# A change to a kernel

A Trainium2 kernel in Tile for eight cores. Each change is traced through the code before it is run; then its result is given, and at the end why.

## The inputs

From the reference program:

~~~python
kernel_name = 'mk_early_fusion_d1_tok_img1024_r4_171921'
~~~

The reference program's inputs, by name, type and shape, before any split over the cores:

~~~text
x: bfloat16 [16, 3, 112, 112]
txt: bfloat16 [16, 77, 256]
L0_tok_W: bfloat16 [256, 768]
L0_tok_b: bfloat16 [256]
L0_attn_W_attn: bfloat16 [3072, 256]
L0_attn_b_attn: bfloat16 [3072]
L0_attn_W_proj: bfloat16 [256, 1024]
L0_attn_b_proj: bfloat16 [256]
L0_ffn_in_proj_w: bfloat16 [4, 768, 256]
L0_ffn_in_proj_b: bfloat16 [4, 768]
L0_ffn_out_proj_w: bfloat16 [4, 256, 256]
L0_ffn_out_proj_b: bfloat16 [4, 256]
L0_ffn_ln1_w: bfloat16 [4, 256]
L0_ffn_ln1_b: bfloat16 [4, 256]
L0_ffn_lin1_w: bfloat16 [4, 1024, 256]
L0_ffn_lin1_b: bfloat16 [4, 1024]
L0_ffn_lin2_w: bfloat16 [4, 256, 1024]
L0_ffn_lin2_b: bfloat16 [4, 256]
L0_ffn_ln2_w: bfloat16 [4, 256]
L0_ffn_ln2_b: bfloat16 [4, 256]
L0_ffn_gate_w: bfloat16 [4, 256]
L0_ffn_gate_b: bfloat16 [4]
~~~

## The kernel

This version passes the check below. Parts that the changes do not touch are left out, as marked.

~~~python
from concourse import mybir
import concourse.bass as bass
BF = mybir.dt.bfloat16
F32 = mybir.dt.float32
U32 = mybir.dt.uint32
ACT = mybir.ActivationFunctionType
OP = mybir.AluOpType
ET = mybir.EngineType
T = 126
EPS = 1e-5
GROUP = [list(range(8))]
PAIRS = ("core_a", "core_b")
ALL8 = PAIRS + ("hbm",)
def input_shard_spec():
    return {
        "x": (ALL8, None, None, None),
        "txt": (ALL8, None, None),
        "L0_attn_W_proj": (None, ALL8),
        "L0_ffn_in_proj_w": (PAIRS, "hbm", None),
        "L0_ffn_out_proj_w": (PAIRS, None, "hbm"),
        "L0_ffn_lin1_w": (PAIRS, "hbm", None),
        "L0_ffn_lin2_w": (PAIRS, None, "hbm"),
    }
class Event:
    def __init__(self, t=None):
        self.t = t
def O(**c):
    return ("op", list(c.items()), False)
def N(**c):
    return ("op", list(c.items()), True)
class Cost(float):
    cols = None
def pe(cols, n=1, dyn=0):
    c = Cost(max(cols / 1950.0, n * 0.03, dyn * 0.107))
    c.cols = cols
    return c
class Proc:
    def __init__(self, gen, prio, t):
        self.gen, self.prio, self.ready, self.pend, self.eng, self.req = gen, prio, t, t, None, None
class Sched:
    def __init__(self, banks, filler):
        self.t = {e: 0.0 for e in "PAVG"}
        self.t["P"] = 0.8
        self.filler = filler
        self.recent = []
        self.free = [0.0] * banks
        self.procs = []
    def add(self, gen, prio=0, t=0.0):
        p = Proc(gen, prio, t)
        self.procs.append(p)
        self.step(p, None)
# ... lines 52 to 71 left out
    def start(self, p):
        r = p.req
        if r[0] == "wait":
            return None if r[1].t is None else (max(p.ready, r[1].t), 0, None)
        if r[0] == "bank":
# ... lines 77 to 83 left out
        return best
    def run(self):
        while self.procs:
            cand = [(self.start(p), p) for p in self.procs]
            cand = [(s, p) for s, p in cand if s is not None]
            assert cand, "nothing can run"
            lo = min(s[0] for s, _ in cand)
            s, p = min((x for x in cand if x[0][0] <= lo + 0.06), key=lambda x: (x[1].prio, x[0][0]))
            r = p.req
            if r[0] == "wait":
                p.ready = s[0]
                self.step(p, None)
            elif r[0] == "bank":
                p.ready = max(p.ready, self.free[r[1] - 1])
                del self.free[:r[1]]
                self.step(p, None)
            else:
                if s[2] == "P":
                    while s[0] - self.t["P"] > 0.3:
                        self.recent = [x for x in self.recent if x[0] > self.t["P"] - 3.4]
                        if sum(x[1] for x in self.recent) < 4400:
                            self.filler()
                            self.recent.append((self.t["P"], 512))
                            self.t["P"] += 0.27
                        else:
                            self.t["P"] += 0.1
                    c = getattr(s[1], "cols", None)
                    self.recent.append((s[0], s[1] * 1200 if c is None else c))
                end = s[0] + s[1]
                self.t[s[2]] = end
                p.eng = s[2]
                if r[2]:
                    p.pend = max(p.pend, end)
                else:
                    p.ready = end
                self.step(p, s[2])
class K:
    def __init__(self, tc, ins, outs):
        self.tc, self.nc, self.ins, self.out = tc, tc.nc, ins, outs[0]
    def loads(self):
        nc, sb, ins = self.nc, self.sb, self.ins
        sp, ac = nc.sync.dma_start, nc.scalar.dma_start
        self.xA = xA = sb.tile([42, 16, 112], BF, name="xA")
        sp(out=xA[:], in_=ins["x"].rearrange("b c (g p) w -> (b c g) p w", p=16))
        self.wtok = wtok = sb.tile([128, 2, 768], BF, name="wtok")
        ac(out=wtok[:], in_=ins["L0_tok_W"].rearrange("(c p) k -> p c k", p=128))
        self.raw = raw = sb.tile([128, 16, 256], BF, name="raw")
        wv = ins["L0_attn_W_attn"].rearrange("(s m p) d -> p s m d", s=3, p=128)
        rv = raw[:].rearrange("p (s m) d -> p s m d", s=2)
        rows = self.rows1
        self.txt = txt = sb.tile([77, 2, 256], BF, name="txt")
        sp(out=txt[:], in_=ins["txt"].rearrange("b t d -> t b d"))
        sp(out=rows[0:1, 0:256], in_=ins["L0_tok_b"].rearrange("(a d) -> a d", a=1))
        sp(out=rv[:, 0, 0:2, :], in_=wv[:, 0, 0:2, :])
        ac(out=rv[:, 1, 0:2, :], in_=wv[:, 1, 0:2, :])
        sp(out=self.bt[0:16], in_=ins["L0_attn_b_attn"].rearrange("(m p) -> m p", p=128)[0:16])
        sp(out=rv[:, 0, 2:8, :], in_=wv[:, 0, 2:8, :])
        ac(out=rv[:, 1, 2:8, :], in_=wv[:, 1, 2:8, :])
        sa = sb.tile([128, 4, 128], BF, name="sh_a")
        sp(out=sa[:, 2:4, :], in_=ins["L0_attn_W_proj"].rearrange("(o p) d -> p o d", p=128))
        pid = nc.sync.partition_id()
        sp(out=sa[:, 0:2, :].rearrange("p k d -> p (k d)"), in_=ins["L0_attn_W_attn"][bass.ds(pid * 128 + 2048, 128), :])
        sp(out=rows[0:1, 512:1536], in_=ins["L0_attn_b_attn"].rearrange("(a d) -> a d", a=1)[:, 2048:3072])
        si = sb.tile([128, 8, 128], BF, name="sh_i")
        sp(out=si[:, 0:6, :].rearrange("p (o k) d -> p o (k d)", k=2),
           in_=ins["L0_ffn_in_proj_w"].rearrange("e (o p) d -> p (e o) d", p=128))
        sp(out=si[:, 6:8, :], in_=ins["L0_ffn_out_proj_w"].rearrange("e (o p) d -> p (e o) d", p=128))
        s1 = sb.tile([128, 8, 128], BF, name="sh_1")
        sp(out=s1[:].rearrange("p (o k) d -> p o (k d)", k=2),
           in_=ins["L0_ffn_lin1_w"].rearrange("e (o p) d -> p (e o) d", p=128))
        s2 = sb.tile([128, 8, 128], BF, name="sh_2")
        sp(out=s2[:].rearrange("p (o k) d -> p o (k d)", k=4),
           in_=ins["L0_ffn_lin2_w"].rearrange("e (o p) d -> p (e o) d", p=128))
        self.sh = [sa, si, s1, s2]
        sp(out=rows[0:1, 256:512], in_=ins["L0_attn_b_proj"].rearrange("(a d) -> a d", a=1))
        self.gw = gw = sb.tile([4, 256], BF, name="gw")
        sp(out=gw[:], in_=ins["L0_ffn_gate_w"][:, :])
        self.gb = gb = sb.tile([1, 4], BF, name="gb")
        sp(out=gb[:], in_=ins["L0_ffn_gate_b"].rearrange("(a e) -> a e", a=1))
        er = self.erows
        for i, n in ((0, "L0_ffn_out_proj_b"), (1, "L0_ffn_lin2_b"), (3, "L0_ffn_ln2_b"), (4, "L0_ffn_ln2_w")):
            sp(out=er[i:i + 1, :], in_=ins[n].rearrange("e (a d) -> a e d", a=1))
        ib = ins["L0_ffn_in_proj_b"]
        sp(out=er[2:3, :].rearrange("a (e d) -> a e d", e=4), in_=ib.rearrange("e (m d) -> m e d", m=3)[2:3])
        tb = self.etab
        sp(out=tb[0:2], in_=ib.rearrange("e (m p) -> m e p", p=128)[0:2])
        sp(out=tb[8:16], in_=ins["L0_ffn_lin1_b"].rearrange("e (m p) -> m e p", p=128))
        sp(out=tb[16:18], in_=ins["L0_ffn_ln1_w"].rearrange("e (m p) -> m e p", p=128))
        sp(out=tb[18:20], in_=ins["L0_ffn_ln1_b"].rearrange("e (m p) -> m e p", p=128))
    def consts(self):
        nc, sb = self.nc, self.sb
        g, v = nc.gpsimd, nc.vector
        def tile(shape, dt, name):
            t = sb.tile(shape, dt, name=name)
            setattr(self, name, t)
            return t
        def sel(t, pattern, op, fill, base, cm):
            g.affine_select(out=t, in_=t, pattern=pattern, compare_op=op, fill=fill, base=base, channel_multiplier=cm)
# ... lines 182 to 204 left out
        colf = tile([128, 1], F32, "colf")
# ... lines 206 to 224 left out
        cz = tile([T, T], F32, "cz")
# ... lines 226 to 232 left out
        tmp = sb.tile([128, 4, 2], F32, name="partmp")
# ... lines 234 to 246 left out
        tile([T, 96], F32, "rz")
        tile([T, 8], F32, "es")
        tile([128, 2, 2, T], BF, "x2T")
        tile([128, 2, 2, T], BF, "hT")
        tile([128, 8, 2, 2, T], BF, "qk_")
        tile([128, 2, 2, 147], BF, "xT")
        tile([128, 6, 256], BF, "wT")
        tile([128, 4, 1024], BF, "wa")
        tile([128, 8, 512], BF, "wa2")
        tile([128, 8], F32, "gT")
        tile([1, 4], F32, "gbf")
    def mm(self, shape=(128, 512), dt=F32):
        return self.ps.tile(list(shape), dt, name="mm", tag="mm")
    def cp(self, e, out, in_):
        if e == "A":
            self.nc.scalar.copy(out=out, in_=in_)
        elif e == "V":
            self.nc.vector.tensor_copy(out=out, in_=in_)
        else:
            self.nc.gpsimd.tensor_copy(out=out, in_=in_)
    def mul(self, *a, **k):
        self.nc.tensor.matmul(*a, **k)
    def tr(self, out, in_):
        n = in_.partition_size()
        self.nc.tensor.transpose(out, in_, self.idb[0:n, 0:n])
    def sel(self, r, n):
        return self.idb[:, r:r + n].unsqueeze(2).to_broadcast([128, n, T])
    def wblock(self, blocks, out, ev):
        n = len(blocks)
        yield ("bank", 1)
        pt = self.mm((128, 1024), BF)
        for i in range(0, n, 4):
            yield O(P=pe(128, 1) * min(4, n - i))
            for j in range(i, min(n, i + 4)):
                self.tr(pt[:, j * 128:j * 128 + 128], blocks[j])
        e = yield O(V=0.6 * n / 8, A=0.9 * n / 8)
        self.cp(e, out, pt[:, 0:n * 128])
        yield ("free", 1)
        yield ("set", ev)
    def share(self, idx, order, name):
# ... lines 287 to 289 left out
        every = self.wa2 if name == "a" else self.sb.tile([128, 8, n], BF, name=f"w_{name}")
        if name != "a":
            setattr(self, "w" + name, every[:].rearrange("p r f -> p (r f)"))
        yield ("wait", self.dma["s" + name])
        mine = sh[:].rearrange("p a b -> p (a b)")
        yield from self.wblock([sh[:, b, :] for b in order], mine, Event())
# ... lines 296 to 299 left out
        if name == "a":
            yield ("wait", self.dma["wa"])
            yield ("set", self.ev["wv"])
    def image(self):
        nc, sb = self.nc, self.sb
        yield ("wait", self.dma["x"])
        xB = sb.tile([42, 2, 7, 128], BF, name="xB")
        for h in range(2):
# ... lines 308 to 321 left out
        for n in ("wtA", "wtB"):
            yield ("wait", self.ev[n])
        yield ("bank", 1)
        ph = self.mm((98, 256))
        yield O(P=pe(7 * 256))
# ... lines 327 to 330 left out
        xn = sb.tile([98, 256], BF, name="xni")
        yield from self.norm(ph[:], xn[:])
        yield N(A=0.28)
        self.hi = sb.tile([98, 256], BF, name="hi")
# ... lines 335 to 337 left out
        pt = self.mm((128, 2, 98), BF)
        yield O(P=0.12)
# ... lines 340 to 345 left out
    def text(self):
        nc, sb, w = self.nc, self.sb, self.work
        yield ("wait", self.dma["txt"])
        mv = w.tile([77, 2, 2], F32, name="mvt", bufs=1)
        for b in range(2):
            st = w.tile([T, 6], F32, name="st")
# ... lines 352 to 355 left out
        rs = w.tile([77, 2], F32, name="rst", bufs=1)
        yield O(A=0.19)
        nc.scalar.activation(out=rs[:], in_=mv[:, :, 1], func=ACT.Ln, bias=self.eps[0:77, :])
        yield O(A=0.1)
        nc.scalar.activation(out=rs[:], in_=rs[:], func=ACT.Exp, scale=-0.5)
        xn = sb.tile([77, 2, 256], BF, name="xnt")
        yield ("bank", 1)
        pt = self.mm((128, 2, 2, 78), BF)
# ... lines 364 to 374 left out
    def stats(self, src, cost=0.34):
        nc, w = self.nc, self.work
        n = src.partition_size()
        st = w.tile([T, 6], F32, name="st")
        yield O(V=cost)
        nc.vector.bn_stats(out=st[0:n], in_=src)
        mv = w.tile([T, 2], F32, name="mv")
        yield O(V=0.08)
        nc.vector.bn_aggr(out=mv[0:n], in_=st[0:n])
        rs = w.tile([T, 1], F32, name="rs")
        yield O(A=0.19)
        nc.scalar.activation(out=rs[0:n], in_=mv[0:n, 1:2], func=ACT.Ln, bias=self.eps[0:n, :])
        yield O(A=0.1)
        nc.scalar.activation(out=rs[0:n], in_=rs[0:n], func=ACT.Exp, scale=-0.5)
        return mv[0:n], rs[0:n]
    def norm(self, src, dst):
        mv, rs = yield from self.stats(src)
        yield O(V=0.45)
        self.nc.vector.tensor_scalar(out=dst, in0=src, scalar1=mv[:, 0:1], scalar2=rs, op0=OP.subtract, op1=OP.mult)
    def tables(self):
        nc = self.nc
        yield ("wait", self.dma["g"])
        yield ("bank", 1)
        pg = self.mm((128, 8), BF)
        yield O(P=0.1)
        for k in range(2):
            self.tr(pg[:, k * 4:k * 4 + 4], self.gw[:, k * 128:k * 128 + 128])
        yield O(V=0.08)
        nc.vector.tensor_copy(out=self.gT[:], in_=pg[:])
        yield ("free", 1)
        yield O(V=0.08)
        nc.vector.tensor_copy(out=self.gbf[:], in_=self.gb[:])
    def qk(self, c):
        nc = self.nc
        for n in ("hT", "tT", f"wa{c // 2}"):
            yield ("wait", self.ev[n])
        yield ("bank", 1)
        pq = self.mm((128, 2, 2 * T))
        for i in range(2):
            biased = i == 0 or c == 0
            yield O(P=pe(252 * (2 + biased)))
            if biased:
                self.mul(pq[:, i, :], lhsT=self.bt[:], rhs=self.idb[:, i * 8 + c:i * 8 + c + 1].to_broadcast([128, 2 * T]),
                         start=True, stop=False)
            for k in range(2):
                o = ((c % 2 * 2 + i) * 2 + k) * 128
                self.mul(pq[:, i, :], lhsT=self.wa[:, c // 2, o:o + 128], rhs=self.hT[:, k].rearrange("p b t -> p (b t)"),
                         start=(k == 0 and not biased), stop=(k == 1))
        e = yield O(A=0.48, V=0.6)
        self.cp(e, self.qk_[:, c].rearrange("p i b t -> p i (b t)"), pq[:])
        yield ("free", 1)
        yield ("set", self.ev[f"qk{c}"])
    def values(self, b):
        for n in ("hT", "tT", "wv"):
            yield ("wait", self.ev[n])
        for half in range(2):
            yield ("bank", 1)
            pv = self.mm((T, 512))
            yield O(P=pe(1536))
            o = half * 512
            self.mul(pv[:], lhsT=self.esel[:, 0, :], rhs=self.rows1[:, 512 + o:1024 + o], start=True, stop=False)
            for k in range(2):
                self.mul(pv[:], lhsT=self.hT[:, k, b, :], rhs=self.wa2[:, half * 4:half * 4 + 4, k * 128:k * 128 + 128],
                         start=False, stop=(k == 1))
            e = yield O(V=0.6, A=0.48)
            self.cp(e, self.vA[:, b, half * 8:half * 8 + 8, 0:64], pv[:].rearrange("p (h d) -> p h d", d=64))
            yield ("free", 1)
        yield ("set", self.ev[f"v{b}"])
    def mask(self, b):
        nc, sb, w = self.nc, self.sb, self.work
        yield ("wait", self.ev["qk0"])
        yield ("bank", 1)
        pb = self.mm((T, 2, T))
        yield O(P=0.2)
        self.mul(pb[:, 0, :], lhsT=self.qk_[0:64, 0, 0, b, :], rhs=self.qk_[0:64, 0, 1, b, :], start=True, stop=True)
        s0 = w.tile([T, T], F32, name="s0", bufs=2)
        yield O(V=0.2)
        nc.vector.scalar_tensor_tensor(out=s0[:], in0=pb[:, 0, :], scalar=0.0, in1=self.sl[:], op0=OP.max, op1=OP.mult)
        yield O(P=0.28)
        self.mul(pb[:, 1, :], lhsT=self.tri[:], rhs=s0[:], start=True, stop=True)
        ff = pb[:, 1, :]
        wk = w.tile([T, T], F32, name="wk", bufs=2)
        yield O(V=0.2)
        nc.vector.scalar_tensor_tensor(out=wk[:], in0=ff, scalar=-1.0, in1=self.neg[:], op0=OP.mult, op1=OP.add)
        ec = w.tile([T, T], F32, name="ec", bufs=2)
        yield N(A=0.16)
        nc.scalar.activation(out=ec[:], in_=ff, func=ACT.Exp, scale=-1.0)
        nff = sb.tile([T, T], F32, name=f"nff{b}")
        yield N(A=0.16)
        nc.scalar.activation(out=nff[:], in_=ff, func=ACT.Copy, scale=-1.0)
        nc.gpsimd.tensor_tensor(out=ec[:], in0=ec[:], in1=self.cz[:], op=OP.mult)
        yield ("free", 1)
        m8 = w.tile([T, 8], F32, name="m8", bufs=2)
# ... lines 468 to 472 left out
        keep = sb.tile([T, T], F32, name=f"keep{b}")
        yield O(V=0.2)
        nc.vector.scalar_tensor_tensor(out=keep[:], in0=wk[:], scalar=-2e38, in1=self.dg[:], op0=OP.is_lt, op1=OP.max)
        m = w.tile([T, T], BF, name="m", bufs=2)
        yield O(V=0.2)
        nc.vector.tensor_tensor(out=m[:], in0=keep[:], in1=ec[:], op=OP.mult)
        self.nff[b] = (nff, keep)
        yield ("bank", 1)
        pt = self.mm((T, T), BF)
        yield O(P=0.08)
        self.tr(pt[:], m[:])
        mT = self.mT[b] = sb.tile([T, T], BF, name=f"mT{b}")
        e = yield O(V=0.13, A=0.16)
        self.cp(e, mT[:], pt[:])
        yield ("free", 1)
        yield ("set", self.ev[f"m{b}"])
    def scores(self, b, g):
        nc = self.nc
        for c in range(4):
            yield ("wait", self.ev[f"qk{g * 4 + c}"])
        pT = self.pT[b][:, g]
        yield ("bank", 2)
        s = [self.mm((T, 4, T)) for _ in range(2)]
        yield O(P=0.6)
        for c in range(4):
            for r in range(2):
                rr = slice(r * 64, r * 64 + 64)
                self.mul(s[r][:, c, :], lhsT=self.qk_[rr, g * 4 + c, 1, b, :], rhs=self.qk_[rr, g * 4 + c, 0, b, :],
                         start=True, stop=True)
        for r in range(2):
            yield N(A=0.57)
            i = b * 4 + g * 2 + r
            nc.scalar.activation(out=pT[:, r], in_=s[r][:], func=ACT.Exp, scale=0.125, accum_out=self.es[:, i:i + 1])
        yield ("join",)
        yield ("free", 2)
        yield ("wait", self.ev[f"m{b}"])
        yield O(V=0.6)
        v = pT.rearrange("k r c q -> k (r c) q")
        nc.vector.tensor_tensor(out=v, in0=v, in1=self.mT[b][:].unsqueeze(1).to_broadcast([T, 8, T]), op=OP.mult)
        yield ("set", self.ev[f"p{b}{g}"])
    def attn(self, b):
        nc, w = self.nc, self.work
        pT = self.pT[b]
        yn = w.tile([T, 16, 64], BF, name="yn", bufs=2)
        yield ("wait", self.ev[f"v{b}"])
        for h0, n in ((0, 4), (4, 4), (8, 4), (12, 4)):
            yield ("wait", self.ev[f"p{b}{h0 // 8}"])
            yield ("bank", 1)
            py = self.mm((T, n, 65))
            yield O(P=pe(65 * n, 2 * n))
            for i in range(n):
                h = h0 + i
                self.mul(py[:, i, :], lhsT=pT[:, h // 8, h % 2, h % 8 // 2, :], rhs=self.vA[:, b, h, :], start=True, stop=True)
            rz = self.rz[:, b * 16 + h0:b * 16 + h0 + n]
            yield O(V=0.09)
            nc.vector.reciprocal(out=rz, in_=py[:, :, 64])
            yield O(V=0.34)
            nc.vector.tensor_tensor(out=yn[:, h0:h0 + n, :], in0=py[:, :, 0:64],
                                    in1=rz.unsqueeze(2).to_broadcast([T, n, 64]), op=OP.mult)
            yield ("free", 1)
        ynf = yn[:].rearrange("q h d -> q (h d)")
        yT = w.tile([128, 8, T], BF, name="yT", bufs=2)
        yield ("bank", 2)
        pt = self.mm((128, 8, T), BF)
        po = self.mm((T, 256))
        yield N(P=pe(768))
        self.mul(po[:], lhsT=self.esel[:, 0, :], rhs=self.rows1[:, 256:512], start=True, stop=False)
        self.mul(po[:], lhsT=self.shift[:], rhs=self.txt[:, b, :], start=False, stop=False)
        self.mul(po[:], lhsT=self.shI[:, b, :], rhs=self.hi[:], start=False, stop=False)
        for c0 in (0, 4):
            yield O(P=pe(512))
            for c in range(c0, c0 + 4):
                self.tr(pt[:, c, :], ynf[:, c * 128:c * 128 + 128])
            e = yield N(A=0.48, V=0.33)
            self.cp(e, yT[:, c0:c0 + 4], pt[:, c0:c0 + 4])
        yield ("join",)
        yield ("free", 1)
        yield O(P=pe(8 * 256))
        for c in range(8):
            self.mul(po[:], lhsT=yT[:, c, :], rhs=self.wa2[:, c, 256:512], start=False, stop=(c == 7))
        yield ("set", self.ev[f"po{b}"])
        h2 = self.h2[:, b, :]
        yield N(A=0.28)
        nc.scalar.copy(out=h2, in_=po[:])
        yield from self.norm(po[:], self.x[:, b, :])
        yield ("free", 1)
        yield ("add", self.gate(b))
        xb = w.tile([T, 256], BF, name="xb", bufs=2)
        e = yield O(A=0.27, V=0.2)
        self.cp(e, xb[:], self.x[:, b, :])
        yield ("bank", 1)
        pt = self.mm((128, 2, T), BF)
        yield O(P=0.15)
        for k in range(2):
            self.tr(pt[:, k, :], xb[:, k * 128:k * 128 + 128])
        e = yield O(A=0.27, V=0.2)
        self.cp(e, self.x2T[:, b], pt[:])
        yield ("free", 1)
        yield ("set", self.ev[f"x2T{b}"])
    def gate(self, b):
        nc, sb, w = self.nc, self.sb, self.work
        yield ("bank", 1)
        ps = self.mm((128, 16))
        yield O(P=0.5)
        for k in range(2):
            self.mul(ps[:, k:k + 1], lhsT=self.x[:, b, k * 128:k * 128 + 128], rhs=self.colf[0:T, :], start=True, stop=True)
        xm = w.tile([128, 2], F32, name="xm", bufs=2)
        yield O(V=0.08)
        nc.vector.tensor_scalar(out=xm[:], in0=ps[:, 0:2], scalar1=1.0 / T, scalar2=None, op0=OP.mult)
        yield O(P=0.4)
        for k in range(2):
            self.mul(ps[0:1, 4:8], lhsT=xm[:, k:k + 1], rhs=self.gT[:, k * 4:k * 4 + 4], start=(k == 0), stop=(k == 1))
        lg = w.tile([1, 8], F32, name="lg", bufs=2)
        nc.gpsimd.memset(lg[:, 4:8], -1e30)
        yield O(V=0.08)
        nc.vector.tensor_tensor(out=lg[:, 0:4], in0=ps[0:1, 4:8], in1=self.gbf[:], op=OP.add)
        mx = w.tile([1, 8], F32, name="mx", bufs=2)
        ix = sb.tile([1, 8], U32, name=f"ix{b}")
        yield O(V=0.16)
        nc.vector.max_with_indices(out_max=mx[:], out_indices=ix[:], in_=lg[:])
        yield ("add", self.gatew(b, mx, ps))
        if b == 0:
            yield ("wait", self.ev["po1"])
        yield O(P=1.9)
        self.exp_of[b] = [nc.values_load(ix[0:1, s:s + 1], engines=[ET.PE], min_val=0, max_val=3,
                                         skip_runtime_bounds_check_because="index of the largest of four") for s in range(2)]
        yield ("set", self.ev[f"e{b}"])
        offs = [nc.values_load(ix[0:1, s:s + 1], engines=[ET.SP], min_val=0, max_val=3,
                               skip_runtime_bounds_check_because="index of the largest of four") * 2048 for s in range(2)]
        for s in range(2):
            for i, src in enumerate((self.wl1, self.wl2)):
                nc.sync.dma_start(out=self.own[b * 2 + s][:, i * 2048:i * 2048 + 2048], in_=src[:, bass.ds(offs[s], 2048)])
            yield ("set", self.ev[f"w{b * 2 + s}"])
    def gatew(self, b, mx, ps):
        nc, sb, w = self.nc, self.sb, self.work
        ng = w.tile([1, 1], F32, name="ng", bufs=2)
        yield O(V=0.08)
        nc.vector.tensor_scalar(out=ng[:], in0=mx[:, 0:1], scalar1=-1.0, scalar2=None, op0=OP.mult)
        ge = w.tile([1, 4], F32, name="ge", bufs=2)
        gs = w.tile([1, 1], F32, name="gs", bufs=2)
        yield O(A=0.3)
        nc.scalar.activation(out=ge[:], in_=mx[:, 0:4], func=ACT.Exp, bias=ng[:], accum_out=gs[:])
        yield O(V=0.08)
        nc.vector.reciprocal(out=gs[:], in_=gs[:])
        yield O(V=0.14)
        nc.vector.tensor_scalar(out=ge[:, 0:2], in0=ge[:, 0:2], scalar1=gs[:], scalar2=None, op0=OP.mult)
        yield O(P=0.45)
        self.mul(ps[:, 8:10], lhsT=self.onesf[:], rhs=ge[:, 0:2], start=True, stop=True)
        gv = self.gv[b] = sb.tile([128, 2], F32, name=f"gv{b}")
        yield O(V=0.08)
        nc.vector.tensor_copy(out=gv[:], in_=ps[:, 8:10])
        yield ("free", 1)
        gl = w.tile([128, 2, T], BF, name="gl", bufs=2)
        for s in range(2):
            yield O(V=0.2)
            nc.vector.tensor_scalar(out=gl[:, s, :], in0=self.esel[:, 3, :], scalar1=gv[:, s:s + 1], scalar2=None, op0=OP.mult)
        yield ("wait", self.ev[f"e{b}"])
        yield ("bank", 1)
        pa = self.mm((T, 256))
        yield O(P=0.45)
        for s in range(2):
            self.mul(pa[:], lhsT=gl[:, s, :], rhs=self.erows[:, bass.ds(self.exp_of[b][s] * 256, 256)], start=(s == 0), stop=(s == 1))
        yield O(V=0.38)
        nc.vector.tensor_tensor(out=self.acc[:, b, :], in0=pa[:], in1=self.h2[:, b, :], op=OP.add)
        yield ("free", 1)
        yield ("set", self.ev[f"acc{b}"])
    def expert(self, b, slot):
        nc, sb, w = self.nc, self.sb, self.work
        yield ("wait", self.ev[f"x2T{b}"])
        yield ("wait", self.ev[f"e{b}"])
        e = self.exp_of[b][slot]
        base = e * 2048
        xT = self.x2T[:, b]
        tab = self.etab[:].rearrange("p e f -> p (e f)")[:, bass.ds(e * 128, 128)]
        row = self.erows[:, bass.ds(e * 256, 256)]
        yield ("bank", 1)
        pq = self.mm((128, 4, T))
        yield O(P=pe(1260, 9, 9))
        self.mul(pq[:, 0:2, :], lhsT=tab, rhs=self.sel(0, 2), start=True, stop=True)
        for m in range(4):
            for k in range(2):
                o = m // 3 * 1024 + k * 384 + m % 3 * 128
                self.mul(pq[:, m, :], lhsT=self.wi[:, bass.ds(base + o, 128)], rhs=xT[:, k, :],
                         start=(m >= 2 and k == 0), stop=(k == 1), skip_group_check=True)
        qm = w.tile([128, 2, 2, T], BF, name="qm")
        kT = w.tile([128, 2, T], BF, name="kf")
        for p in range(2):
            eng = yield N(A=0.36, V=0.4)
            if eng == "A":
                nc.scalar.activation(out=qm[:, p], in_=pq[:, 0:2, :], func=ACT.Identity, scale=self.par[:, p:p + 1])
            else:
                nc.vector.tensor_scalar(out=qm[:, p], in0=pq[:, 0:2, :], scalar1=self.par[:, p:p + 1], scalar2=None, op0=OP.mult)
        eng = yield N(A=0.27, V=0.33)
        self.cp(eng, kT[:], pq[:, 2:4, :])
        yield ("join",)
        yield ("free", 1)
        yield ("add", self.fvalues(b, slot, e, row), 10 + b * 2 + slot)
        pT = w.tile([T, 4, 4, T], BF, name="pT")
        for half in range(2):
            yield ("bank", 2)
            s = [self.mm((T, 4, T)) for _ in range(2)]
            yield O(P=0.5)
            for i in range(4):
                for r in range(2):
                    rr = slice((half * 2 + r) * 32, (half * 2 + r) * 32 + 32)
                    self.mul(s[r][:, i, :], lhsT=kT[rr, i // 2, :], rhs=qm[rr, i % 2, i // 2, :], start=True, stop=True)
            yield ("add", self.exps(pT, half, s, b * 2 + slot))
        for half in range(2):
            yield ("wait", self.ev[f"f{b * 2 + slot}{half}"])
        yield ("wait", self.ev[f"fv{b * 2 + slot}"])
        v = self.vF[:, b * 2 + slot]
        yield ("bank", 1)
        po = self.mm((T, 16, 17))
        yield O(P=0.9)
        for r in range(4):
            for c in range(2):
                for p in range(2):
                    h = c * 8 + r * 2 + p
                    self.mul(po[:, h, :], lhsT=pT[:, r, c * 2 + p, :], rhs=v[:, h, :], start=True, stop=True)
        i0 = 32 + (b * 2 + slot) * 16
        rz = self.rz[:, i0:i0 + 16]
        yield O(V=0.1)
        nc.vector.reciprocal(out=rz, in_=po[:, :, 16])
        on = w.tile([T, 16, 16], BF, name="on")
        yield O(V=0.36)
        nc.vector.tensor_tensor(out=on[:], in0=po[:, :, 0:16], in1=rz.unsqueeze(2).to_broadcast([T, 16, 16]), op=OP.mult)
        yield ("free", 1)
        yield ("bank", 1)
        pt = self.mm((128, 2, T), BF)
        onf = on[:].rearrange("q h d -> q (h d)")
        yield O(P=0.25)
        for k in range(2):
            self.tr(pt[:, k, :], onf[:, k * 128:k * 128 + 128])
        oT = w.tile([128, 2, T], BF, name="oT")
        eng = yield O(A=0.27, V=0.25)
        self.cp(eng, oT[:], pt[:])
        yield ("free", 1)
        yield ("bank", 1)
        pr = self.mm((T, 256))
        yield O(P=pe(1024, 5, 3))
        self.mul(pr[:], lhsT=self.esel[:, 0, :], rhs=row, start=True, stop=False)
        for k in range(2):
            self.mul(pr[:, k * 128:k * 128 + 128], lhsT=xT[:, k, :], rhs=self.idb[:], start=False, stop=False)
        for k in range(2):
            self.mul(pr[:], lhsT=oT[:, k, :], rhs=self.wi[:, bass.ds(base + k * 1024 + 768, 256)], start=False, stop=(k == 1))
        n1 = w.tile([T, 256], BF, name="n1")
        yield from self.norm(pr[:], n1[:])
        yield ("free", 1)
        yield ("bank", 1)
        pt = self.mm((128, 512), BF)
        p1 = pt[:, 0:2 * T].rearrange("p (k t) -> p k t", k=2)
        yield O(P=0.25)
        for k in range(2):
            self.tr(p1[:, k, :], n1[:, k * 128:k * 128 + 128])
        x1 = w.tile([128, 2, T], BF, name="x1")
        nw = self.nw[b * 2 + slot]
        for k in range(2):
            eng = yield N(V=0.3, A=0.3)
            if eng == "A":
                nc.scalar.activation(out=x1[:, k, :], in_=p1[:, k, :], func=ACT.Identity, scale=nw[:, 8 + k:9 + k],
                                     bias=nw[:, 10 + k:11 + k])
            else:
                nc.vector.tensor_scalar(out=x1[:, k, :], in0=p1[:, k, :], scalar1=nw[:, 8 + k:9 + k], scalar2=nw[:, 10 + k:11 + k],
                                        op0=OP.mult, op1=OP.add)
        yield ("join",)
        yield ("free", 1)
        f = w.tile([128, 8, T], BF, name="f")
        own = self.own[b * 2 + slot]
        yield ("wait", self.ev[f"w{b * 2 + slot}"])
        for half in range(2):
            yield ("bank", 1)
            pf = self.mm((128, 4, T))
            for j in range(4):
                yield O(P=pe(2 * T, 2))
                for k in range(2):
                    o = half * 1024 + k * 512 + j * 128
                    self.mul(pf[:, j, :], lhsT=own[:, o:o + 128], rhs=x1[:, k, :], start=(k == 0), stop=(k == 1))
            yield ("add", self.relu(f, half, pf, b * 2 + slot))
        yield ("bank", 1)
        p2 = self.mm((T, 2, 256))
        yield O(P=pe(768, 4, 2))
        self.mul(p2[:, 1, :], lhsT=self.esel[:, 4, :], rhs=row, start=True, stop=True)
        self.mul(p2[:, 0, :], lhsT=self.esel[:, 1, :], rhs=row, start=True, stop=False)
        for k in range(2):
            self.mul(p2[:, 0, k * 128:k * 128 + 128], lhsT=x1[:, k, :], rhs=self.idb[:], start=False, stop=False)
        for half in range(2):
            yield ("wait", self.ev[f"r{b * 2 + slot}{half}"])
            yield O(P=pe(1024, 4))
            for c in range(half * 4, half * 4 + 4):
                self.mul(p2[:, 0, :], lhsT=f[:, c, :], rhs=own[:, 2048 + c * 256:2304 + c * 256], start=False, stop=(c == 7))
        mv, rs = yield from self.stats(p2[:, 0, :])
        rg = w.tile([T, 1], F32, name="rg")
        yield ("wait", self.ev[f"acc{b}"])
        yield O(V=0.08)
        nc.vector.tensor_tensor(out=rg[:], in0=rs[:], in1=self.gv[b][0:T, slot:slot + 1], op=OP.mult)
        t = w.tile([T, 256], F32, name="t")
        yield O(V=0.4)
        nc.vector.tensor_scalar(out=t[:], in0=p2[:, 0, :], scalar1=mv[:, 0:1], scalar2=rg[:], op0=OP.subtract, op1=OP.mult)
        u = w.tile([T, 256], F32, name="u")
        yield O(V=0.4)
        nc.vector.tensor_tensor(out=u[:], in0=t[:], in1=p2[:, 1, :], op=OP.mult)
        yield ("free", 1)
        if slot:
            yield ("wait", self.ev[f"a{b}"])
        dst = self.res[0:T, b, :] if slot else self.acc[:, b, :]
        eng = yield O(G=0.45, V=0.35)
        (nc.gpsimd if eng == "G" else nc.vector).tensor_tensor(out=dst, in0=u[:], in1=self.acc[:, b, :], op=OP.add)
        if not slot:
            yield ("set", self.ev[f"a{b}"])
    def exps(self, pT, half, s, i):
        for r in range(2):
            yield N(A=0.48)
            self.nc.scalar.activation(out=pT[:, half * 2 + r], in_=s[r][:], func=ACT.Exp, scale=0.25)
        yield ("free", 2)
        yield ("set", self.ev[f"f{i}{half}"])
    def relu(self, f, half, pf, i):
        nc = self.nc
        nw = self.nw[i]
        for j in range(4):
            c = half * 4 + j
            eng = yield N(A=0.26, V=0.27)
            if eng == "A":
                nc.scalar.activation(out=f[:, c, :], in_=pf[:, j, :], func=ACT.Relu, bias=nw[:, c:c + 1])
            else:
                nc.vector.tensor_scalar(out=f[:, c, :], in0=pf[:, j, :], scalar1=nw[:, c:c + 1], scalar2=0.0, op0=OP.add, op1=OP.max)
        yield ("join",)
        yield ("free", 1)
        yield ("set", self.ev[f"r{i}{half}"])
    def fvalues(self, b, slot, e, row):
        nc, w = self.nc, self.work
        xT = self.x2T[:, b]
        yield ("bank", 1)
        pv = self.mm((128, 512))
        yield O(P=pe(772, 4, 4))
        self.mul(pv[0:T, 0:256], lhsT=self.esel[:, 2, :], rhs=row, start=True, stop=False)
        for k in range(2):
            self.mul(pv[0:T, 0:256], lhsT=xT[:, k, :], rhs=self.wi[:, bass.ds(e * 2048 + 1024 + k * 384 + 128, 256)],
                     start=False, stop=(k == 1))
        self.mul(pv[:, 256:268], lhsT=self.etab[:].rearrange("p e f -> p (e f)")[:, bass.ds(e * 128, 128)], rhs=self.idb[:, 8:20],
                 start=True, stop=True)
        v = self.vF[:, b * 2 + slot]
        eng = yield O(V=0.35, A=0.3)
        self.cp(eng, v[:, :, 0:16], pv[0:T, 0:256].rearrange("k (h d) -> k h d", d=16))
        nw = self.nw[b * 2 + slot] = w.tile([128, 12], F32, name="nw")
        yield O(V=0.08)
        nc.vector.tensor_copy(out=nw[:], in_=pv[:, 256:268])
        yield ("free", 1)
        yield ("set", self.ev[f"fv{b * 2 + slot}"])
    def body(self):
        sb = self.sb
        self.dma = {k: Event(t) for k, t in dict(x=2.5, wt=3.9, txt=3.4, w0=4.7, w1=7.3, sa=8.5, si=9.3, sl1=10.2, sl2=11.0,
                                                 g=13.0, wa=15.0).items()}
        names = ["hT", "tT", "wtA", "wtB", "wv", "v0", "v1", "m0", "m1", "p00", "p01", "p10", "p11", "x2T0", "x2T1",
                 "e0", "e1", "acc0", "acc1", "a0", "a1", "po0", "po1", "w0", "w1", "w2", "w3"]
        names += [f"wa{i}" for i in range(4)] + [f"qk{i}" for i in range(8)] + [f"fv{i}" for i in range(4)]
        names += [f"{a}{i}{h}" for a in "fr" for i in range(4) for h in range(2)]
        self.ev = {n: Event() for n in names}
        self.nff, self.mT, self.exp_of, self.gv, self.nw = {}, {}, {}, {}, {}
        self.pT = [self.work.tile([T, 2, 2, 4, T], BF, name="pT") for _ in range(2)]
        dummy = self.pw.tile([128, 512], F32, name="warm")
        def filler():
            self.mul(dummy[:], lhsT=self.wz[:, 0:128], rhs=self.wz[:], start=True, stop=True)
        flat = [self.raw[:].rearrange("p m d -> p (m d)"), self.wa[:].rearrange("p g d -> p (g d)"),
                self.wa2[:].rearrange("p r d -> p (r d)"), self.sb.tile([128, 4096], BF, name="own3")[:]]
        self.own = [flat[0], flat[1], flat[2], flat[3]]
        S = Sched(7, filler)
        def after(d, gen):
            yield ("wait", self.dma[d])
            yield from gen
        S.add(self.image(), 0)
        S.add(self.text(), 0.2)
        wt = [self.wtok[:, i % 2, i // 2 * 128:i // 2 * 128 + 128] for i in range(12)]
        wT = self.wT[:].rearrange("p a b -> p (a b)")
        S.add(after("wt", self.wblock(wt[0:8], wT[:, 0:1024], self.ev["wtA"])), 0)
        S.add(after("wt", self.wblock(wt[8:12], wT[:, 1024:1536], self.ev["wtB"])), 0)
        for g in range(4):
            blk = [self.raw[:, i * 8 + c, k * 128:k * 128 + 128] for c in (2 * g, 2 * g + 1) for i in range(2) for k in range(2)]
            S.add(after("w0" if g == 0 else "w1", self.wblock(blk, self.wa[:, g, :], self.ev[f"wa{g}"])), 2 + g * 0.1)
        S.add(self.tables(), 7)
        for i, (order, name) in enumerate(([[0, 1, 2, 3], "a"], ([0, 2, 4, 1, 3, 5, 6, 7], "i"),
                                           ([0, 2, 4, 6, 1, 3, 5, 7], "l1"), ([0, 4, 1, 5, 2, 6, 3, 7], "l2"))):
            S.add(self.share(i, order, name), 1.5 + i * 0.1)
        S.add(self.qk(0), 1)
        for b in range(2):
            S.add(self.mask(b), 1.1 + b * 0.1)
        for c in range(1, 8):
            S.add(self.qk(c), 3)
        for b in range(2):
            S.add(self.values(b), 5 + b * 0.1)
            for g in range(2):
                S.add(self.scores(b, g), 4 + b + g * 0.1)
            S.add(self.attn(b), 3 + b * 0.5)
            for s in range(2):
                S.add(self.expert(b, s), 10 + b * 2 + s)
        S.run()
        self.est = dict(S.t)
        print("EST", self.est, sorted((round(e.t, 1), n) for n, e in self.ev.items()))
    def run(self):
        nc, tc = self.nc, self.tc
        with tc.sbuf_pool(name="sb", bufs=1) as sb, tc.sbuf_pool(name="work", bufs=4) as work, \
                tc.psum_pool(name="ps", bufs=7) as ps, tc.psum_pool(name="pw", bufs=1) as pw:
            self.sb, self.work, self.ps, self.pw = sb, work, ps, pw
            with tc.manual_schedule(engines={ET.PE, ET.DVE, ET.Activation}):
                self.consts()
                self.loads()
                self.body()
            every = self.raw[:].rearrange("p m d -> p (m d)")[:, 0:4096].rearrange("p (r f) -> p r f", r=8)
            with tc.collective(replica_groups=GROUP, shared_outs=[every], sems=1, stream="out") as cc:
                (recv,) = cc.sems
                cc.remote_dma_broadcast_einops(every, self.res[:].rearrange("p b d -> p (b d)"), remote_sem=recv,
                                               repeat="R p f -> S p R f")
                cc.wait_inc(recv, 16, acquire=[every])
            ov = self.out.rearrange("(r b) t d -> t r b d", b=2)
            ev = every[0:T].rearrange("p r (b d) -> p r b d", b=2)
            nc.sync.dma_start(out=ov[:, 0:4], in_=ev[:, 0:4])
            nc.scalar.dma_start(out=ov[:, 4:8], in_=ev[:, 4:8])
def kernel(tc, ins, outs):
    K(tc, ins, outs).run()
~~~

## The check

Each version is built for the chip and then run in the instruction-level simulator with its race detector on. The run must end, and the outputs must be finite and agree with the reference within bounds. A version can fail by a data race, a semaphore race, a deadlock, NaN or inf, wrong values, a read of memory that it has not written, or a refusal by the build. The simulator fills memory that was never written with NaN and refuses most reads of bytes that still belong to an earlier tile. Tile gives a tile its slot at its first write; tiles of one tag take their slots in the order in which the code first writes them, while other ready work may be reordered; a deadlock over slots is found when the kernel is built.

## Change 1, to the kernel above

~~~diff
--- before.py
+++ after.py
@@ -491,6 +491,13 @@
         for c in range(4):
             yield ("wait", self.ev[f"qk{g * 4 + c}"])
         pT = self.pT[b][:, g]
+        if self.safe:
+            for r in range(2):
+                rr = slice(r * 64, r * 64 + 64)
+                yield from self.safe_p(pT[:, r], [(self.qk_[rr, g * 4 + c, 0, b, :], self.qk_[rr, g * 4 + c, 1, b, :])
+                                                  for c in range(4)], 0.125, self.nff[b][0])
+            yield ("set", self.ev[f"p{b}{g}"])
+            return
         yield ("bank", 2)
         s = [self.mm((T, 4, T)) for _ in range(2)]
         yield O(P=0.6)
@@ -510,6 +517,34 @@
         v = pT.rearrange("k r c q -> k (r c) q")
         nc.vector.tensor_tensor(out=v, in0=v, in1=self.mT[b][:].unsqueeze(1).to_broadcast([T, 8, T]), op=OP.mult)
         yield ("set", self.ev[f"p{b}{g}"])
+    def safe_p(self, out, qk, scale, bias):
+        nc, w = self.nc, self.work
+        yield ("bank", 5)
+        s = self.mm((T, 4, T))
+        yield O(P=0.4)
+        for i, (q, k) in enumerate(qk):
+            self.mul(s[:, i, :], lhsT=q, rhs=k, start=True, stop=True)
+        t = w.tile([T, 4, T], F32, name="sf_t", bufs=1)
+        mx = w.tile([T, 4], F32, name="sf_m", bufs=1)
+        yield O(V=0.6)
+        nc.vector.tensor_scalar(out=t[:], in0=s[:], scalar1=scale, scalar2=None, op0=OP.mult)
+        if bias is not None:
+            yield O(V=0.6)
+            nc.vector.tensor_tensor(out=t[:], in0=t[:], in1=bias[:].unsqueeze(1).to_broadcast([T, 4, T]), op=OP.add)
+        yield O(V=0.6)
+        nc.vector.reduce_max(out=mx[:], in_=t[:], axis=mybir.AxisListType.X)
+        yield O(V=0.6)
+        nc.vector.tensor_tensor(out=t[:], in0=t[:], in1=mx[:].unsqueeze(2).to_broadcast([T, 4, T]), op=OP.subtract)
+        p = w.tile([T, 4, T], BF, name="sf_p", bufs=1)
+        yield O(A=0.5)
+        nc.scalar.activation(out=p[:], in_=t[:], func=ACT.Exp)
+        pt = self.mm((T, 4, 128), BF)
+        yield O(P=0.4)
+        for i in range(4):
+            self.tr(pt[:, i, 0:T], p[:, i, :])
+        yield O(V=0.4)
+        nc.vector.tensor_copy(out=out, in_=pt[:, :, 0:T])
+        yield ("free", 5)
     def attn(self, b):
         nc, w = self.nc, self.work
         pT = self.pT[b]
@@ -530,6 +565,7 @@
             nc.vector.tensor_tensor(out=yn[:, h0:h0 + n, :], in0=py[:, :, 0:64],
                                     in1=rz.unsqueeze(2).to_broadcast([T, n, 64]), op=OP.mult)
             yield ("free", 1)
+        yield ("set", self.ev[f"y{b}"])
         ynf = yn[:].rearrange("q h d -> q (h d)")
         yT = w.tile([128, 8, T], BF, name="yT", bufs=2)
         yield ("bank", 2)
@@ -587,11 +623,11 @@
         yield O(V=0.08)
         nc.vector.tensor_tensor(out=lg[:, 0:4], in0=ps[0:1, 4:8], in1=self.gbf[:], op=OP.add)
         mx = w.tile([1, 8], F32, name="mx", bufs=2)
-        ix = sb.tile([1, 8], U32, name=f"ix{b}")
+        ix = self.ix[b]
         yield O(V=0.16)
         nc.vector.max_with_indices(out_max=mx[:], out_indices=ix[:], in_=lg[:])
         yield ("add", self.gatew(b, mx, ps))
-        if b == 0:
+        if b == 0 and not self.safe:
             yield ("wait", self.ev["po1"])
         yield O(P=1.9)
         self.exp_of[b] = [nc.values_load(ix[0:1, s:s + 1], engines=[ET.PE], min_val=0, max_val=3,
@@ -618,7 +654,7 @@
         nc.vector.tensor_scalar(out=ge[:, 0:2], in0=ge[:, 0:2], scalar1=gs[:], scalar2=None, op0=OP.mult)
         yield O(P=0.45)
         self.mul(ps[:, 8:10], lhsT=self.onesf[:], rhs=ge[:, 0:2], start=True, stop=True)
-        gv = self.gv[b] = sb.tile([128, 2], F32, name=f"gv{b}")
+        gv = self.gv[b]
         yield O(V=0.08)
         nc.vector.tensor_copy(out=gv[:], in_=ps[:, 8:10])
         yield ("free", 1)
@@ -654,8 +690,8 @@
                 o = m // 3 * 1024 + k * 384 + m % 3 * 128
                 self.mul(pq[:, m, :], lhsT=self.wi[:, bass.ds(base + o, 128)], rhs=xT[:, k, :],
                          start=(m >= 2 and k == 0), stop=(k == 1), skip_group_check=True)
-        qm = w.tile([128, 2, 2, T], BF, name="qm")
-        kT = w.tile([128, 2, T], BF, name="kf")
+        qm = w.tile([128, 2, 2, T], BF, name="qm", bufs=3)
+        kT = w.tile([128, 2, T], BF, name="kf", bufs=3)
         for p in range(2):
             eng = yield N(A=0.36, V=0.4)
             if eng == "A":
@@ -669,6 +705,12 @@
         yield ("add", self.fvalues(b, slot, e, row), 10 + b * 2 + slot)
         pT = w.tile([T, 4, 4, T], BF, name="pT")
         for half in range(2):
+            if self.safe:
+                for r in (half * 2, half * 2 + 1):
+                    rr = slice(r * 32, r * 32 + 32)
+                    yield from self.safe_p(pT[:, r], [(qm[rr, i % 2, i // 2, :], kT[rr, i // 2, :]) for i in range(4)], 0.25, None)
+                yield ("set", self.ev[f"f{b * 2 + slot}{half}"])
+                continue
             yield ("bank", 2)
             s = [self.mm((T, 4, T)) for _ in range(2)]
             yield O(P=0.5)
@@ -693,7 +735,8 @@
         rz = self.rz[:, i0:i0 + 16]
         yield O(V=0.1)
         nc.vector.reciprocal(out=rz, in_=po[:, :, 16])
-        on = w.tile([T, 16, 16], BF, name="on")
+        yield ("set", self.ev[f"z{b * 2 + slot}"])
+        on = w.tile([T, 16, 16], BF, name="on", bufs=3)
         yield O(V=0.36)
         nc.vector.tensor_tensor(out=on[:], in0=po[:, :, 0:16], in1=rz.unsqueeze(2).to_broadcast([T, 16, 16]), op=OP.mult)
         yield ("free", 1)
@@ -703,7 +746,7 @@
         yield O(P=0.25)
         for k in range(2):
             self.tr(pt[:, k, :], onf[:, k * 128:k * 128 + 128])
-        oT = w.tile([128, 2, T], BF, name="oT")
+        oT = w.tile([128, 2, T], BF, name="oT", bufs=3)
         eng = yield O(A=0.27, V=0.25)
         self.cp(eng, oT[:], pt[:])
         yield ("free", 1)
@@ -715,7 +758,8 @@
             self.mul(pr[:, k * 128:k * 128 + 128], lhsT=xT[:, k, :], rhs=self.idb[:], start=False, stop=False)
         for k in range(2):
             self.mul(pr[:], lhsT=oT[:, k, :], rhs=self.wi[:, bass.ds(base + k * 1024 + 768, 256)], start=False, stop=(k == 1))
-        n1 = w.tile([T, 256], BF, name="n1")
+        yield ("set", self.ev[f"o{b * 2 + slot}"])
+        n1 = w.tile([T, 256], BF, name="n1", bufs=3)
         yield from self.norm(pr[:], n1[:])
         yield ("free", 1)
         yield ("bank", 1)
@@ -724,7 +768,7 @@
         yield O(P=0.25)
         for k in range(2):
             self.tr(p1[:, k, :], n1[:, k * 128:k * 128 + 128])
-        x1 = w.tile([128, 2, T], BF, name="x1")
+        x1 = w.tile([128, 2, T], BF, name="x1", bufs=3)
         nw = self.nw[b * 2 + slot]
         for k in range(2):
             eng = yield N(V=0.3, A=0.3)
@@ -736,7 +780,7 @@
                                         op0=OP.mult, op1=OP.add)
         yield ("join",)
         yield ("free", 1)
-        f = w.tile([128, 8, T], BF, name="f")
+        f = w.tile([128, 8, T], BF, name="f", bufs=3)
         own = self.own[b * 2 + slot]
         yield ("wait", self.ev[f"w{b * 2 + slot}"])
         for half in range(2):
@@ -765,10 +809,10 @@
         yield ("wait", self.ev[f"acc{b}"])
         yield O(V=0.08)
         nc.vector.tensor_tensor(out=rg[:], in0=rs[:], in1=self.gv[b][0:T, slot:slot + 1], op=OP.mult)
-        t = w.tile([T, 256], F32, name="t")
+        t = w.tile([T, 256], F32, name="t", bufs=2)
         yield O(V=0.4)
         nc.vector.tensor_scalar(out=t[:], in0=p2[:, 0, :], scalar1=mv[:, 0:1], scalar2=rg[:], op0=OP.subtract, op1=OP.mult)
-        u = w.tile([T, 256], F32, name="u")
+        u = w.tile([T, 256], F32, name="u", bufs=2)
         yield O(V=0.4)
         nc.vector.tensor_tensor(out=u[:], in0=t[:], in1=p2[:, 1, :], op=OP.mult)
         yield ("free", 1)
@@ -822,18 +866,21 @@
         sb = self.sb
         self.dma = {k: Event(t) for k, t in dict(x=2.5, wt=3.9, txt=3.4, w0=4.7, w1=7.3, sa=8.5, si=9.3, sl1=10.2, sl2=11.0,
                                                  g=13.0, wa=15.0).items()}
-        names = ["hT", "tT", "wtA", "wtB", "wv", "v0", "v1", "m0", "m1", "p00", "p01", "p10", "p11", "x2T0", "x2T1",
-                 "e0", "e1", "acc0", "acc1", "a0", "a1", "po0", "po1", "w0", "w1", "w2", "w3"]
-        names += [f"wa{i}" for i in range(4)] + [f"qk{i}" for i in range(8)] + [f"fv{i}" for i in range(4)]
+        names = ["hT", "tT", "wtA", "wtB", "wv"] + [f"wa{i}" for i in range(4)] + [f"qk{i}" for i in range(8)]
+        names += [f"{a}{b}" for a in ("v", "m", "p0", "p1", "x2T", "e", "acc", "a", "po", "y") for b in range(2)]
+        names += [f"{a}{i}" for a in ("fv", "w", "z", "o") for i in range(4)]
         names += [f"{a}{i}{h}" for a in "fr" for i in range(4) for h in range(2)]
         self.ev = {n: Event() for n in names}
-        self.nff, self.mT, self.exp_of, self.gv, self.nw = {}, {}, {}, {}, {}
+        self.nff, self.mT, self.exp_of, self.nw = {}, {}, {}, {}
+        self.ix = [self.sb.tile([1, 8], U32, name=f"ix{b}") for b in range(2)]
+        self.gv = [self.sb.tile([128, 2], F32, name=f"gv{b}") for b in range(2)]
+        self.safe = False
         self.pT = [self.work.tile([T, 2, 2, 4, T], BF, name="pT") for _ in range(2)]
         dummy = self.pw.tile([128, 512], F32, name="warm")
         def filler():
             self.mul(dummy[:], lhsT=self.wz[:, 0:128], rhs=self.wz[:], start=True, stop=True)
         flat = [self.raw[:].rearrange("p m d -> p (m d)"), self.wa[:].rearrange("p g d -> p (g d)"),
-                self.wa2[:].rearrange("p r d -> p (r d)"), self.sb.tile([128, 4096], BF, name="own3")[:]]
+                self.sb.tile([128, 4096], BF, name="own2")[:], self.sb.tile([128, 4096], BF, name="own3")[:]]
         self.own = [flat[0], flat[1], flat[2], flat[3]]
         S = Sched(7, filler)
         def after(d, gen):
@@ -859,14 +906,70 @@
             S.add(self.qk(c), 3)
         for b in range(2):
             S.add(self.values(b), 5 + b * 0.1)
+        S.add(self.guard(), 9)
+        self.layers(S)
+        self.est = dict(S.t)
+        print("EST", self.est, sorted((round(e.t, 1), n) for n, e in self.ev.items()))
+    def layers(self, S):
+        for b in range(2):
             for g in range(2):
                 S.add(self.scores(b, g), 4 + b + g * 0.1)
             S.add(self.attn(b), 3 + b * 0.5)
             for s in range(2):
                 S.add(self.expert(b, s), 10 + b * 2 + s)
         S.run()
-        self.est = dict(S.t)
-        print("EST", self.est, sorted((round(e.t, 1), n) for n, e in self.ev.items()))
+    def guard(self):
+        nc, sb = self.nc, self.sb
+        ok = sb.tile([T, 104], F32, name="ok")
+        def inside(src, c0, n, lo, hi):
+            if lo is not None:
+                yield O(V=0.13)
+                nc.vector.tensor_scalar(out=ok[:, c0:c0 + n], in0=src, scalar1=lo, scalar2=None, op0=OP.is_ge)
+                yield O(V=0.13)
+                nc.vector.scalar_tensor_tensor(out=ok[:, c0:c0 + n], in0=src, scalar=hi, in1=ok[:, c0:c0 + n], op0=OP.is_le,
+                                               op1=OP.mult)
+            else:
+                yield O(V=0.13)
+                nc.vector.tensor_scalar(out=ok[:, c0:c0 + n], in0=src, scalar1=hi, scalar2=None, op0=OP.is_le)
+        for b in range(2):
+            yield ("wait", self.ev[f"y{b}"])
+        yield from inside(self.rz[:, 0:32], 0, 32, 1e-16, 1e13)
+        yield from inside(self.es[:], 96, 8, None, 1e13)
+        for i in range(4):
+            yield ("wait", self.ev[f"z{i}"])
+        yield from inside(self.rz[:, 32:96], 32, 64, 1e-30, 1e26)
+        for i in range(4):
+            yield ("wait", self.ev[f"o{i}"])
+        yield ("bank", 1)
+        pk = self.mm((1, 104))
+        yield O(P=0.25)
+        self.mul(pk[:], lhsT=self.colf[0:T, :], rhs=ok[:], start=True, stop=True)
+        cnt = sb.tile([1, 1], F32, name="cnt")
+        yield O(V=0.2)
+        nc.vector.reduce_sum(out=cnt[:], in_=pk[:], axis=mybir.AxisListType.X)
+        yield ("free", 1)
+        cnti = sb.tile([1, 1], U32, name="cnti")
+        yield O(V=0.08)
+        nc.vector.tensor_copy(out=cnti[:], in_=cnt[:])
+        yield O(P=1.4)
+        self.fine = nc.values_load(cnti[0:1, 0:1], min_val=0, max_val=T * 104,
+                                   skip_runtime_bounds_check_because="a count of T * 104 comparisons")
+    def fallback(self):
+        nc = self.nc
+        self.safe = True
+        for e in self.ev.values():
+            e.t = 0.0
+        for n in [f"{a}{b}" for a in ("p0", "p1", "x2T", "e", "acc", "a", "po", "y") for b in range(2)] + \
+                [f"{a}{i}" for a in ("fv", "w", "z", "o") for i in range(4)] + \
+                [f"{a}{i}{h}" for a in "fr" for i in range(4) for h in range(2)]:
+            self.ev[n].t = None
+        for b in range(2):
+            nff, keep = self.nff[b]
+            nc.vector.tensor_tensor(out=keep[:], in0=keep[:], in1=self.cz[:], op=OP.mult)
+            nc.vector.tensor_tensor(out=nff[:], in0=nff[:], in1=keep[:], op=OP.mult)
+            nc.vector.tensor_scalar(out=keep[:], in0=keep[:], scalar1=-1.0, scalar2=1e30, op0=OP.add, op1=OP.mult)
+            nc.vector.tensor_tensor(out=nff[:], in0=nff[:], in1=keep[:], op=OP.add)
+        self.layers(Sched(7, lambda: None))
     def run(self):
         nc, tc = self.nc, self.tc
         with tc.sbuf_pool(name="sb", bufs=1) as sb, tc.sbuf_pool(name="work", bufs=4) as work, \
@@ -876,6 +979,8 @@
                 self.consts()
                 self.loads()
                 self.body()
+                with tc.If(self.fine < T * 104 + 5):
+                    self.fallback()
             every = self.raw[:].rearrange("p m d -> p (m d)")[:, 0:4096].rearrange("p (r f) -> p r f", r=8)
             with tc.collective(replica_groups=GROUP, shared_outs=[every], sems=1, stream="out") as cc:
                 (recv,) = cc.sems
~~~

### Trace

1. The diff, hunk by hunk.
 - `scores` gains a safe branch that writes `pT[:, r]` through `safe_p`.
 - `safe_p` is new: two "mm" PSUM tiles, and SBUF tags `sf_t`, `sf_m`, `sf_p` with `bufs=1`.
 - `attn` sets `y{b}`. `gate` uses `self.ix[b]` and skips `po1` in safe mode. `gatew` uses `self.gv[b]`.
 - `expert`: `qm`, `kf`, `on`, `oT`, `n1`, `x1`, `f` go to 3 slots and `t`, `u` to 2. It gains a safe branch and events `z`, `o`.
 - `body`: new event names, `ix` and `gv` made once, `own[2]` becomes a new tile `own2`, and `guard` is added.
 - `layers` is split out; `guard`, `fallback` and a `tc.If` are new.

2. When does the If run? `guard` writes 1 or 0 into `ok`: columns 0:32, 96:104, 32:96, so all 104. The matmul with `colf[0:T]` and the row sum give at most 126*104 = 13104. The test is `self.fine < T * 104 + 5`, that is, below 13109. Every count satisfies it, so the fallback runs each time and its result is the output. It recomputes the real answer, so the safe path must be exact.

3. Guard operands. `rz` columns 0..31 come from `attn` (b*16+h0), columns 32..95 from the four experts, and `es` index b*4+g*2+r covers 0..7. All are written before `y` and `z` are set. `pk` is [1,104] fp32 in one bank, and 13104 is exact in fp32. Nothing unwritten is read.

4. Are all events present? `p{b}{g}` gives p00, p01, p10, p11, and the comprehension `p0`, `p1` with b yields the same four. `fallback` clears p, x2T, e, acc, a, po, y, fv, w, z, o, f and r. It leaves `qk`, `m`, `v` at 0.0, and `layers` does not recompute those. Every cleared name is set again by scores, attn, gate, gatew, expert, fvalues, relu, or the safe branch for `f`. This closes.

5. Do the inputs of the second pass survive? `attn` reads `self.wa2[:, c, 256:512]`. Formerly `own[2]` was `wa2`, and the expert DMA would have overwritten it; now `own[2]` is `own2`. Before the final broadcast, `own[0]` = raw and `own[1]` = wa are read otherwise only by the q/k preparation, which is not repeated. `qk_`, `vA`, `wi`, `txt`, `hi`, `erows` and `etab` are not rewritten by the printed lines of `layers`. `acc[b]` is altered in place by slot 0, but `gatew` in the fallback rewrites it from a recomputed `h2`. This closes.

6. Mask algebra. In `mask` ff is [q,k] and nff = -ff; keep is 0/1. The fallback gives keep = keep*cz, nff = nff*keep + (keep-1)*1e30: kept entries hold -ff and others -1e30. `cz` is filled in left-out lines; `m = keep*ec*cz` shows it is the multiplicative causal mask. `safe_p` computes s*0.125 + nff, subtracts the row maximum over k, and applies Exp. That matches exp(0.125 s)*exp(-ff)*keep up to a row factor, which the ones column cancels. No row is empty if the diagonal is kept, as `max` with `dg` suggests.

7. Orientation. The main path has lhsT=k, rhs=q, giving [k,q]. `safe_p` has lhsT=q, rhs=k, giving [q,k]; four transposes then give [k,q]. For the experts, pairs i use `qm[rr, i % 2, i // 2]` and `kT[rr, i // 2]`, as in the main loop, and the output is `pT[:, r]` with r = 0..3. Shapes are [T,4,T] on both sides. This closes.

8. Legality. `s` is 4*126*4 = 2016 bytes, within a 2048-byte bank. `pt` is 4*128*2 = 1024 bytes; each transpose writes 126 elements, an even unit-step run from a 256-byte multiple, which suits the Trainium skill's PSUM rule for 2-byte transposes. Each `safe_p` call uses one row range, so one bank never receives different row tiles at once; the skill's PSUM page warns only about different ones. Each vector instruction has at most one PSUM tensor.

9. Bank accounting. `bank 5` of 7 allows one `safe_p` at a time, though only two tiles are used, so the single slots of `sf_t`, `sf_m`, `sf_p` are taken in sequence. Can the holders of the remaining banks block? `p2` is held while waiting on `r` and `acc`; up to four `p2` leave three banks, `gatew` needs one, and `relu` asks for none: it frees the one its `pf` already holds. No holder waits on a `safe_p`. The scheduler does not stick.

10. Slots of tag `pT`: is there a cycle? `self.pT[0]` and `[1]` are made once and written again in the fallback, so they hold two of four slots until then. Main experts 0 and 1 take the other two; expert 2's first exp on ACT then needs expert 0's `po` matmuls finished. Priorities 10, 11, 12 put expert 0's exps (4*0.48) and expert 1's ahead on ACT, and expert 0's `po` is ready about 1.9 us before expert 2's exps come up. Its predecessors are emitted earlier still. For expert 3 against expert 1 the same lead exists, through expert 2's exps. In the fallback the `safe_p` calls are serial with the same priorities. No cycle appears, though `start` and `step` are partly left out.

11. Tags cut to 3. Expert 3's `f` or `x1` waits for expert 0's last matmuls into `p2`, which have the better priority. `p2` of expert 0 needs `r00`, `r01`, `acc0`, all earlier work. `t` at 2 is vector-local; `u` at 2 is written on Vector and read by the final add, on GpSimd or Vector. In the fallback `po1` is not awaited for e0; that wait only delayed the register load.

12. `ix` and `gv` had fixed names in a `bufs=1` pool, where a second tile would need the first's slot; making them once removes that.

13. Space. Added: 8192 + 2016 + 1008 + 416 and some small ones. Saved: 1008+504+512+504+512+504+2016 = 5560, plus 4*1024 = 4096. Growth is about 2 KiB. The full total cannot be formed, since many `consts` tiles are left out.

14. End of kernel. `every` aliases raw, and the collective follows the If; `own[0]` was raw before too, and its accesses are tracked as accesses of the same tile. `res` is written again inside the If before the broadcast reads it.

15. Weighing. The riskiest access is the second write of `self.pT[b]` while expert tiles share its tag; it closes through the two other slots and the priority order. Remaining doubts are a slot deadlock and space. The forecast is a pass.

Verdict before the run: it passes the check (chance of passing: 63 in 100).

### Result

The version deadlocked.

~~~text
concourse.bass_interp.DeadlockException: Deadlock detected!
Tile qm_1989 (needed by I-1998, InstActivation from kernel.py::698) is waiting for a slot of tag 'qm' (without tag= or offset=, a tile's tag is its name) of pool 'work' (bufs=3); all of that tag's slots are held by qm_1756, qm_1801, qm_1966.
If the tiles on a line above must be live at the same time, raise bufs= for their tag or give some of them another tag.
Core 0, ins I-1999, InstActivation from kernel.py::698 deadlocked waiting for instruction I-1998, InstActivation from kernel.py::698 to start in instruction I-1999
Core 0, ins I-2001, InstTensorCopy from kernel.py::262 deadlocked waiting for instruction I-1999, InstActivation from kernel.py::698 to start in instruction I-2001
Core 0, ins I-2015, InstTensorCopy from kernel.py::262 deadlocked waiting for instruction I-2001, InstTensorCopy from kernel.py::262 to start in instruction I-2015
Core 0, ins I-2017, InstActivation from kernel.py::540 deadlocked waiting for instruction I-2015, InstTensorCopy from kernel.py::262 to start in instruction I-2017
Core 0, ins I-2019, InstTensorCopy from kernel.py::862 deadlocked waiting for instruction I-2015, InstTensorCopy from kernel.py::262 to complete in instruction I-2019
Core 0, ins I-2020, InstTensorCopy from kernel.py::264 deadlocked waiting for instruction I-2019, InstTensorCopy from kernel.py::862 to start in instruction I-2020
Core 0, ins I-2022, InstMatmult from kernel.py::271 deadlocked waiting for instruction I-2017, InstActivation from kernel.py::540 to complete in instruction I-2022
Core 0, ins I-2023, InstMatmult from kernel.py::271 deadlocked waiting for instruction I-2017, InstActivation from kernel.py::540 to complete in instruction I-2023
Core 0, ins I-2023, InstMatmult from kernel.py::271 deadlocked waiting for instruction I-2022, InstMatmult from kernel.py::271 to start in instruction I-2023
Core 0, ins I-2024, InstMatmult from kernel.py::271 deadlocked waiting for in
~~~

## Trying a fix

The message has `qm_1989` needing a fourth slot while `qm_1756`, `qm_1801` and `qm_1966` hold all three; I-2017 at line 540, the `Exp` of `safe_p`, stands behind I-1998 on ACT. Its tail is cut. Line 540 places this in the fallback. There each expert writes `qm` first and keeps it through four `safe_p` calls, which `("bank", 5)` takes singly. Experts 2 and 3 become ready together with `x2T1`, so the fourth write is emitted before expert 0's later `Exp` and score matmuls that would free a slot. `bufs=3` on `qm` set it off; `kf` has the same slip. Expert 3 must start after expert 0's last reads are emitted, which `z0` marks. One wait covers both tags and takes no space, unlike fourth slots.

~~~diff
--- before.py
+++ after.py
@@ -676,4 +676,6 @@
         nc, sb, w = self.nc, self.sb, self.work
         yield ("wait", self.ev[f"x2T{b}"])
+        if self.safe and b * 2 + slot == 3:
+            yield ("wait", self.ev["z0"])
         yield ("wait", self.ev[f"e{b}"])
         e = self.exp_of[b][slot]
~~~

`z0` is set after expert 0's scores, exps and `po` matmuls are emitted, so the fourth `qm` and `kf` writes follow every reader of the slot they take. Expert 3 holds nothing while it waits, and expert 0 needs nothing from it. No tile grows. The later tags with three slots are staggered by the serial `safe_p` calls. Remaining risk lies in faults this deadlock hid, such as another slot order in the fallback or its values. Chance of passing: 77 in 100.

The patched version passed the check.

The run confirms that no slot cycle is left on either pass; whether the wait alone suffices on `kf` was not tested apart, and the patched version was not run on a chip. The patch cures the fault and gives up expert 3's overlap with expert 0 before `z0` in the fallback. "ready together with `x2T1`" is incomplete: both experts also wait for `e1`. `bufs=4` on `qm` and `kf` is another place to mend, at a cost in space; it was not run.

## Why change 1 failed

The deciding rule comes from `run`: priority is compared only among starts within `lo + 0.06`, so a one-bank request that can start earlier goes ahead of a better-priority five-bank one. Emission then fixes the order of the queues that `manual_schedule` lists (PE, DVE and Activation), and there a first write that waits for a slot holds what stands behind it. How `start` times a bank request is in left-out lines, so which request went first is inferred from `run` and from the message's order of instructions. In the first kernel the pool default `bufs=4` gave each expert its own slot.

On a chip. The build stops while the instructions are being ordered, so no program exists and nothing reaches a chip.

The trace in hindsight. Step 11 went wrong, and the end of step 10 rests on the same weak ground. Step 11 is headed "Tags cut to 3" but tests `f`, `x1`, `t` and `u`; it never walks `qm` or `kf`, which an expert writes before its own `safe_p` calls. It relied on expert 0 having "the better priority". Its remark that the `po1` wait "only delayed the register load" is too narrow: `e0` is set after that wait, and experts 0 and 1 wait for `e0`, so the wait held them back too. Step 10, which concerns `pT`, a tag that the message does not name, closed with "the `safe_p` calls are serial with the same priorities. No cycle appears".

The same priorities do not fix the order, since a five-bank request waits for `self.free[r[1] - 1]`, which can be later than a single bank's time. Four experts against three slots, with the experts' `safe_p` costs of 3.5 each serialised, was the count to make.

Step 9 was right that the scheduler does not stick, but its bank model is not the slot order of Tile. Step 13's growth of about 2 KiB recounts correctly (11632 added, 9656 saved), and the patched version adds no tile to it. Step 15 kept slot deadlock as a remaining doubt without following it.

To carry over. When a change cuts a tag's `bufs` below the number of concurrent processes, list on each path the emission order of the first write of the extra tile and the last read of the oldest one. A priority that only breaks near ties does not order them.
